# A change to a kernel

A Trainium2 kernel in Tile for eight cores. Each change is traced through the code before it is run; then its result is given, and at the end why.

## The inputs

From the reference program:

~~~python
kernel_name = 'mk_macaron_d1_jaxref_r8_f04208'
~~~

The reference program's inputs, by name, type and shape, before any split over the cores:

~~~text
L0_attn_x: bfloat16 [4, 512, 256]
L0_attn_wq_codes: bfloat16 [256, 2048]
L0_attn_wq_scales: bfloat16 [8, 2048]
L0_attn_bq: bfloat16 [2048]
L0_attn_wk_codes: bfloat16 [256, 2048]
L0_attn_wk_scales: bfloat16 [8, 2048]
L0_attn_bk: bfloat16 [2048]
L0_attn_wv_codes: bfloat16 [256, 2048]
L0_attn_wv_scales: bfloat16 [8, 2048]
L0_attn_bv: bfloat16 [2048]
L0_attn_wo_codes: bfloat16 [2048, 256]
L0_attn_wo_scales: bfloat16 [64, 256]
L0_attn_bo: bfloat16 [256]
L0_ffn_router_w: bfloat16 [64, 256]
L0_ffn_router_bias: bfloat16 [64]
L0_ffn_gate_w: bfloat16 [64, 64, 256]
L0_ffn_up_w: bfloat16 [64, 64, 256]
L0_ffn_down_w: bfloat16 [64, 256, 64]
L0_ffn_sh_gate_w: bfloat16 [2, 256, 256]
L0_ffn_sh_up_w: bfloat16 [2, 256, 256]
L0_ffn_sh_down_w: bfloat16 [2, 256, 256]
~~~

## The kernel

This version passes the check below. Parts that the changes do not touch are left out, as marked.

~~~python
from concourse import mybir, bass
from concourse.masks import make_identity
BF = mybir.dt.bfloat16
F16 = mybir.dt.float16
F32 = mybir.dt.float32
F32R = mybir.dt.float32r
AF = mybir.ActivationFunctionType
ALU = mybir.AluOpType
AX = mybir.AxisListType
GROUPS = [list(range(8))]
ALL = ("core_a", "core_b", "hbm")
SHIFT = 60.0
EPS = 1e-5
BIG = float(2 ** 20)
def input_shard_spec():
    s = {
        "L0_attn_x": (None, ALL, None),
        "L0_ffn_gate_w": (ALL, None, None),
        "L0_ffn_up_w": (ALL, None, None),
        "L0_ffn_down_w": (ALL, None, None),
    }
    for n in "qkv":
        s["L0_attn_w%s_codes" % n] = (None, ALL)
        s["L0_attn_w%s_scales" % n] = (None, ALL)
        s["L0_attn_b%s" % n] = (ALL,)
    return s
def bcast(ap, shape):
    return ap.to_broadcast(shape)
class Kernel:
    def __init__(self, tc, ins, outs, sb, ps):
        self.tc, self.nc, self.ins, self.out, self.sb, self.ps = tc, tc.nc, ins, outs[0], sb, ps
        self.n = 0
        self.todo = []
    def t(self, shape, dt, name):
        self.n += 1
        return self.sb.tile(shape, dt, name="%s_%d" % (name, self.n))
    def tf(self, shape, dt, name, tag=None):
        return self.sbf.tile(shape, dt, name=name, tag=tag or name)
    def bank(self, dt=F32):
        n = 512 if dt == F32 else 1024
        return self.ps.tile([128, n], dt, name="bank_%s" % ("a" if dt == F32 else "b"), tag="bank")
    def warm(self, n):
        p = self.bank()
        for _ in range(n):
            self.nc.tensor.matmul(p[:, :], self.idbf[:], self.wsrc[:], start=True, stop=True)
    def group(self, stream, dsts):
        assert not self.todo
        self.cm = self.tc.collective(replica_groups=GROUPS, shared_outs=dsts, sems=len(dsts), stream=stream)
        self.cc = self.cm.__enter__()
        self.todo = list(self.cc.sems)
    def exchange(self, dst, src, pattern, stream, kind="repeat"):
        if self.todo:
# ... lines 53 to 57 left out
            return
        with self.tc.collective(replica_groups=GROUPS, shared_outs=[dst], sems=1, stream=stream) as cc:
            (r,) = cc.sems
            inc = cc.remote_dma_broadcast_einops(dst, src, remote_sem=r, **{kind: pattern})
            cc.wait_inc(r, inc, acquire=[dst])
    def constants(self):
        nc = self.nc
        self.id32 = self.t([128, 128], F32, "id32")
        make_identity(nc, self.id32[:])
        self.wsrc = self.t([128, 512], BF, "wsrc")
        nc.vector.memset(self.wsrc[:], 0.0)
        self.mhalf = self.t([128, 2], F32, "mhalf")
        nc.vector.memset(self.mhalf[:], -0.5)
        self.negc = self.t([128, 1], F32, "negc")
        nc.vector.memset(self.negc[:], -SHIFT)
        self.ones = self.t([128, 128], BF, "ones")
        nc.vector.memset(self.ones[:], 1.0)
        C = self.t([128, 128], BF, "C")
        nc.vector.memset(C[:], 0.0)
        nc.vector.memset(C[0:64, 64:128], 1.0)
        blk = self.t([128, 128], BF, "blk")
        nc.vector.memset(blk[:], 0.0)
        nc.vector.memset(blk[0:64, 0:64], 1.0)
        nc.vector.memset(blk[64:128, 64:128], 1.0)
        self.dsel = self.t([128, 2, 8], F32, "dsel")
        nc.vector.memset(self.dsel[:], 0.0)
        for g in range(2):
            for q in range(4):
                nc.vector.memset(self.dsel[32 * q:32 * q + 32, g, 4 * g + q:4 * g + q + 1], 1.0)
        self.idbf = self.t([128, 128], BF, "idbf")
        nc.vector.tensor_copy(self.idbf[:], self.id32[:])
        self.id16 = self.t([128, 128], F16, "id16")
        nc.vector.tensor_copy(self.id16[:], self.id32[:])
        tri = self.t([128, 128], BF, "tri")
        nc.gpsimd.affine_select(out=tri[:], in_=blk[:], pattern=[[1, 128]], compare_op=ALU.is_gt, fill=0.0, base=0, channel_multiplier=-1)
        self.C, self.blk, self.tri = C, blk, tri
        self.iotc = self.t([128, 32, 4], BF, "iotc")
        nc.gpsimd.iota(self.iotc[:], pattern=[[1, 32], [0, 4]], base=0, channel_multiplier=0, allow_small_or_imprecise_dtypes=True)
        self.p32 = self.t([128, 1], F32, "p32")
        for q in range(4):
            nc.gpsimd.iota(self.p32[32 * q:32 * q + 32, :], pattern=[[0, 1]], base=0, channel_multiplier=1, allow_small_or_imprecise_dtypes=True)
    def constants2(self):
        self.perm = self.t([128, 4, 32], F32, "perm")
        self.np32 = self.t([128, 1], F32, "np32")
        self.nc.vector.tensor_scalar(out=self.np32[:], in0=self.p32[:], scalar1=-1.0, scalar2=None, op0=ALU.mult)
        self.nc.vector.tensor_copy(self.perm[:], self.id32[:].rearrange("p (c e) -> p e c", c=32))
    def constants3(self):
        self.sel = self.t([64, 64, 32], BF, "sel")
        self.nc.gpsimd.tensor_copy(self.sel[:], self.idbf[0:64, 0:64].unsqueeze(2).to_broadcast([64, 64, 32]))
    def load_first(self):
        nc, ins = self.nc, self.ins
        self.xb = self.t([128, 2, 256], BF, "xb")
        nc.sync.dma_start(out=self.xb[:], in_=ins["L0_attn_x"][:, :, :].rearrange("b i d -> (b i) d").rearrange("(j p) d -> p j d", p=128))
        self.rw = self.t([64, 256], BF, "rw")
        nc.sync.dma_start(out=self.rw[:], in_=ins["L0_ffn_router_w"][:, :])
        self.rbb = self.t([128, 64], BF, "rbb")
        nc.sync.dma_start(out=self.rbb[:], in_=ins["L0_ffn_router_bias"][:].unsqueeze(0).to_broadcast([128, 64]))
        self.sw = {}
        for k in ("gate", "up"):
            self.load_shared(k)
        self.sT = {}
    def load_shared(self, k):
        w = self.t([128, 4, 256], BF, "s" + k)
        self.nc.sync.dma_start(out=w[:], in_=self.ins["L0_ffn_sh_%s_w" % k][:, :, :].rearrange("s (c p) d -> p (s c) d", p=128))
        self.sw[k] = w
    def load_expert(self):
        nc, ins = self.nc, self.ins
        self.gw = self.tf([128, 4, 256], BF, "gw")
        self.uw = self.tf([128, 4, 256], BF, "uw")
        nc.vector.memset(self.gw[:, 0, 0:1], 0.0)
        for w, k in ((self.gw, "gate"), (self.uw, "up")):
            nc.sync.dma_start(out=w[:], in_=ins["L0_ffn_%s_w" % k][:, :, :].rearrange("(q e) f d -> (e f) q d", e=2))
        self.dw = self.tf([128, 2, 4, 2, 64], BF, "dw")
        for k in range(2):
            for g in range(2):
                nc.sync.dma_start(out=self.dw[:, k, :, g, :], in_=ins["L0_ffn_down_w"][4 * g:4 * g + 4, k * 128:(k + 1) * 128, :].rearrange("e p f -> p e f"))
        self.load_shared("down")
    def load_attn(self):
        nc, ins = self.nc, self.ins
        self.wc, self.ws, self.bias = {}, {}, {}
        for n in "qkv":
            c = self.t([128, 2, 256], BF, "wc" + n)
            nc.sync.dma_start(out=c[:], in_=ins["L0_attn_w%s_codes" % n][:, :].rearrange("(k p) f -> p k f", p=128))
            s = self.t([128, 2, 256], BF, "ws" + n)
            for k in range(2):
                nc.sync.dma_start(out=s[:, k, :], in_=ins["L0_attn_w%s_scales" % n][4 * k:4 * k + 4, :].unsqueeze(1).to_broadcast([4, 32, 256]))
            self.wc[n], self.ws[n] = c, s
            b = self.t([128, 2], BF, "b" + n)
            nc.sync.dma_start(out=b[:], in_=ins["L0_attn_b%s" % n][:].rearrange("(h p) -> p h", p=128), allow_slow_non_contiguous=True)
            self.bias[n] = b
        self.bvr = self.t([128, 256], BF, "bvr")
        nc.sync.dma_start(out=self.bvr[:], in_=ins["L0_attn_bv"][:].unsqueeze(0).to_broadcast([128, 256]))
        self.woc = self.tf([128, 16, 256], BF, "woc")
        nc.sync.dma_start(out=self.woc[:], in_=ins["L0_attn_wo_codes"][:, :].rearrange("(h p) d -> p h d", p=128))
        self.wos = self.tf([128, 16, 256], BF, "wos")
        for blk in range(4):
            nc.sync.dma_start(out=self.wos[32 * blk:32 * blk + 32], in_=ins["L0_attn_wo_scales"][:, :].rearrange("(h k) d -> k h d", k=4)[blk].unsqueeze(0).to_broadcast([32, 16, 256]))
        self.bob = self.t([128, 256], BF, "bob")
        nc.sync.dma_start(out=self.bob[:], in_=ins["L0_attn_bo"][:].unsqueeze(0).to_broadcast([128, 256]))
    def prep_router(self):
        nc = self.nc
        p = self.bank(BF)
        for k in range(2):
            nc.tensor.transpose(p[:, k * 64:k * 64 + 64], self.rw[:, k * 128:(k + 1) * 128], self.idbf[0:64, 0:64])
        self.rwTb = self.t([128, 2, 64], BF, "rwTb")
        nc.scalar.copy(self.rwTb[:], p[:, 0:128].rearrange("p (k e) -> p k e", k=2))
        self.rwT = self.t([128, 2, 64], F32, "rwT")
    def prep_router2(self):
        nc = self.nc
        p = self.bank()
        for k in range(2):
            nc.tensor.matmul(p[:, 0:64], self.ones[:], self.rwTb[:, k, :], start=(k == 0), stop=(k == 1))
        self.sumR = self.t([128, 64], F32, "sumR")
        nc.scalar.copy(self.sumR[:], p[:, 0:64])
        self.rb = self.t([128, 64], F32, "rb")
        nc.vector.tensor_copy(self.rb[:], self.rbb[:])
    def prep_gu(self, i):
        nc = self.nc
        if i == 0:
            self.gu = self.t([128, 2, 8, 128], BF, "gu")
        w = (self.gw, self.uw)[i]
        p = self.bank(BF)
        for q in range(4):
            for k in range(2):
                nc.tensor.transpose(p[:, (q * 2 + k) * 128:(q * 2 + k) * 128 + 128], w[:, q, k * 128:(k + 1) * 128], self.idbf[:])
        for k in range(2):
            nc.scalar.copy(
                self.gu[:, k, :, i * 64:i * 64 + 64].rearrange("p (q e) f -> p q e f", q=4),
                p[:, :].rearrange("p (q k e f) -> p q k e f", q=4, k=2, e=2)[:, :, k],
            )
    def prep_dT(self):
        nc = self.nc
        self.dT = self.t([128, 4, 256], BF, "dT")
        p = self.bank(BF)
        for e in range(4):
            for k in range(2):
                nc.tensor.transpose(p[:, (e * 2 + k) * 128:(e * 2 + k) * 128 + 128], self.dw[:, k, e].rearrange("p g f -> p (g f)"), self.idbf[:])
        nc.scalar.copy(self.dT[:].rearrange("p e d -> p (e d)"), p[:, :])
    def prep_sumW(self):
        nc = self.nc
        q0 = self.bank()
        for e in range(8):
            g, e4 = divmod(e, 4)
            for k in range(2):
                nc.tensor.matmul(q0[32 * e4:32 * e4 + 32, g * 128:g * 128 + 128], self.ones[:, 0:32], self.gu[:, k, e, :], start=(k == 0), stop=(k == 1), tile_position=(0, 32 * e4))
        self.sumW = self.t([128, 2, 128], F32, "sumW")
        nc.scalar.copy(self.sumW[:].rearrange("p g f -> p (g f)"), q0[:, 0:256])
    def prep_shared(self, key):
        nc = self.nc
        w = self.sw[key]
        o = self.t([128, 4, 256], BF, "sT" + key)
        p = self.bank(BF)
        for c in range(4):
            for k in range(2):
                nc.tensor.transpose(p[:, (c * 2 + k) * 128:(c * 2 + k) * 128 + 128], w[:, c, k * 128:(k + 1) * 128], self.idbf[:])
        if key == "down":
            for s in range(2):
                nc.scalar.copy(
                    o[:, s * 2:s * 2 + 2, :].rearrange("p k (c d) -> p k c d", c=2),
                    p[:, s * 512:(s + 1) * 512].rearrange("p (c k d) -> p k c d", c=2, k=2),
                )
        else:
            ov = o[:].rearrange("p c d -> p (c d)").rearrange("p (k c f) -> p k c f", k=2, c=4)
            nc.scalar.copy(ov, p[:, :].rearrange("p (c k f) -> p k c f", c=4, k=2))
        self.sT[key] = o
    def prep_attn(self):
        nc = self.nc
        self.W, self.WR = {}, {}
        for n in "qkv":
            w = self.t([128, 2, 256], F16, "W" + n)
            nc.vector.tensor_tensor(out=w[:], in0=self.wc[n][:], in1=self.ws[n][:], op=ALU.mult)
            self.W[n] = w
            r = self.tf([128, 2, 256], F32R, "WR" + n, tag={"q": "gw", "k": "uw", "v": "dw"}[n])
            nc.scalar.copy(r[:], w[:])
            self.WR[n] = r
        self.bf = {}
        for n in "qkv":
            b = self.t([128, 2], F32, "bf" + n)
            nc.vector.tensor_copy(b[:], self.bias[n][:])
            self.bf[n] = b
        self.bvb = self.t([128, 256], F32, "bvb")
        nc.vector.tensor_copy(self.bvb[:], self.bvr[:])
        self.bigr = self.t([128, 128], F32R, "bigr")
        nc.vector.tensor_scalar(out=self.bigr[:], in0=self.ones[:], scalar1=BIG, scalar2=None, op0=ALU.mult)
        self.tiny = self.t([128, 1], F32, "tiny")
        nc.vector.memset(self.tiny[:], 1e-33)
    def prep_wo(self):
        nc = self.nc
        self.Wo = self.t([128, 16, 256], F32R, "Wo")
        for h in range(16):
            nc.gpsimd.tensor_tensor(out=self.Wo[:, h], in0=self.woc[:, h], in1=self.wos[:, h], op=ALU.mult)
    def f_begin(self, x, first):
        self.fx, self.first = x, first
        t = self.tf
        self.f_st, self.f_mv = t([128, 2, 6], F32, "st"), t([128, 2, 2], F32, "mv")
        self.f_ve, self.f_rstd, self.f_negm = t([128, 2], F32, "ve"), t([128, 2], F32, "rstd"), t([128, 2], F32, "negm")
        self.f_xt = [t([128, 2, 128], BF if first else F32, "xt%d" % j) for j in range(2)]
        self.f_T, self.f_Lb, self.f_e = t([128, 2, 64], F32, "T"), t([128, 2, 64], F32, "Lb"), t([128, 2, 64], F32, "e")
        self.f_em, self.f_nm = t([128, 2, 64], F32, "em"), t([128, 2, 64], F32, "nm")
        self.f_m8, self.f_mx = t([128, 2, 8], F32, "m8"), t([128, 2], F32, "mx")
        self.f_nmx, self.f_ss, self.f_rs = t([128, 2], F32, "nmx"), t([128, 2], F32, "ss"), t([128, 2], F32, "rs")
        self.f_pay = [t([128, 8, 10], F32, "pay%d" % j) for j in range(2)]
        self.f_v = [t([128, 8, 10], F32, "v%d" % j) for j in range(2)]
        self.f_xall = [t([128, 8, 256], BF if first else F16, "xall%d" % j) for j in range(2)]
        self.f_x16 = t([128, 2, 256], F16, "x16")
        self.f_xT16 = t([128, 2, 256], F16, "xT16")
        self.f_hs = t([128, 4, 256], F16, "hs")
        self.f_mk = [t([128, 8, 8], BF, "mk%d" % j) for j in range(2)]
        self.f_tot = [t([128, 8], BF, "tot%d" % j) for j in range(2)]
        self.f_far = [t([128, 8, 8], F32, "far%d" % j) for j in range(2)]
        self.f_posm = [t([128, 8, 8], BF, "posm%d" % j) for j in range(2)]
        self.f_posb = [t([128, 8, 8], BF, "posb%d" % j) for j in range(2)]
        self.f_ex = [t([128, 2, 8, 10], F16, "ex%d" % j) for j in range(2)]
        self.f_oh = t([128, 16, 256], BF, "oh")
        self.f_posT = t([64, 256], BF, "posT")
        self.f_comb = t([128, 16, 256], F16, "comb")
        self.f_xo = self.t([128, 2, 256], F32, "xo") if first else t([128, 2, 256], BF, "xo2")
    def f_stats(self, j):
        nc, x = self.nc, self.fx
        nc.vector.bn_stats(out=self.f_st[:, j, :], in_=x[:, j, :])
        nc.vector.bn_aggr(out=self.f_mv[:, j, :], in_=self.f_st[:, j, :])
        nc.vector.tensor_scalar(out=self.f_ve[:, j:j + 1], in0=self.f_mv[:, j, 1:2], scalar1=EPS, scalar2=None, op0=ALU.add)
        nc.vector.tensor_scalar(out=self.f_negm[:, j:j + 1], in0=self.f_mv[:, j, 0:1], scalar1=-1.0, scalar2=None, op0=ALU.mult)
    def f_rstd_op(self, js):
        c = slice(js[0], js[-1] + 1)
        self.nc.gpsimd.tensor_tensor(out=self.f_rstd[:, c], in0=self.f_ve[:, c], in1=self.mhalf[:, c], op=ALU.pow)
    def f_send_x(self, j):
        src = self.fx[:, j, :] if self.first else self.f_x16[:, j, :]
        self.exchange(self.f_xall[j][:], src, "R p f -> S p R f", "x%d" % j)
    def f_norm16(self, j, eng=None):
        (eng or self.nc.vector).tensor_scalar(out=self.f_x16[:, j, :], in0=self.fx[:, j, :], scalar1=self.f_mv[:, j, 0:1], scalar2=self.f_rstd[:, j:j + 1], op0=ALU.subtract, op1=ALU.mult)
    def f_norm16s(self, j):
        nm = self.tf([128, 1], F32, "nmr")
        self.nc.gpsimd.tensor_tensor(out=nm[:], in0=self.f_negm[:, j:j + 1], in1=self.f_rstd[:, j:j + 1], op=ALU.mult)
        self.nc.scalar.activation(out=self.f_x16[:, j, :], in_=self.fx[:, j, :], func=AF.Identity, scale=self.f_rstd[:, j:j + 1], bias=nm[:, 0:1])
    def f_tr_x(self, j, p=None, copy=None):
        nc = self.nc
        p = p or self.bank(BF if self.first else F32)
        for k in range(2):
            nc.tensor.transpose(p[:, k * 128:(k + 1) * 128], self.fx[:, j, k * 128:(k + 1) * 128], (self.idbf if self.first else self.id32)[:])
        (copy or nc.scalar.copy)(self.f_xt[j][:].rearrange("p k n -> p (k n)"), p[:, 0:256])
    def f_router_mm(self, js):
        nc = self.nc
        self.f_pl = self.bank()
        rw = self.rwTb if self.first else self.rwT
        for j in js:
            for k in range(2):
                nc.tensor.matmul(self.f_pl[:, j * 64:j * 64 + 64], self.f_xt[j][:, k, :], rw[:, k, :], start=(k == 0), stop=(k == 1))
    def f_top(self, js):
        self.f_top_a(js)
        self.f_top_a2(js)
        self.f_top_e(js)
        self.f_top_b(js)
    def f_top_a(self, js, between=None):
        nc = self.nc
        c = slice(js[0], js[-1] + 1)
        T, Lb = self.f_T, self.f_Lb
        for j in js:
            nc.vector.scalar_tensor_tensor(out=T[:, j], in0=self.sumR[:], scalar=self.f_negm[:, j:j + 1], in1=self.f_pl[:, j * 64:j * 64 + 64], op0=ALU.mult, op1=ALU.add)
        nc.vector.tensor_reduce(out=self.f_mx[:, c], in_=T[:, c], axis=AX.X, op=ALU.max)
        if between:
            between()
        for j in js:
            nc.vector.scalar_tensor_tensor(out=Lb[:, j], in0=T[:, j], scalar=self.f_rstd[:, j:j + 1], in1=self.rb[:], op0=ALU.mult, op1=ALU.add)
        nc.vector.scalar_tensor_tensor(out=self.f_nmx[:, c], in0=self.f_mx[:, c], scalar=-1.0, in1=self.f_rstd[:, c], op0=ALU.mult, op1=ALU.mult)
    def f_top_a2(self, js):
        nc, Lb = self.nc, self.f_Lb
        for j in js:
            nc.vector.max(out=self.f_m8[:, j, :], in_=Lb[:, j, :])
        for j in js:
            nc.vector.tensor_scalar(out=self.f_nm[:, j], in0=Lb[:, j], scalar1=self.f_m8[:, j, 3:4], scalar2=-1.0, op0=ALU.is_ge, op1=ALU.add)
    def f_top_e(self, js):
        for j in js:
            self.nc.scalar.activation(out=self.f_e[:, j], in_=self.f_T[:, j], func=AF.Exp, scale=self.f_rstd[:, j:j + 1], bias=self.f_nmx[:, j:j + 1])
    def f_top_b(self, js):
        nc, Lb = self.nc, self.f_Lb
        c = slice(js[0], js[-1] + 1)
        for j in js:
            nc.vector.scalar_tensor_tensor(out=self.f_em[:, j], in0=Lb[:, j], scalar=self.f_m8[:, j, 3:4], in1=self.f_e[:, j], op0=ALU.is_ge, op1=ALU.mult, accum_out=self.f_ss[:, j:j + 1])
        nc.vector.reciprocal(self.f_rs[:, c], self.f_ss[:, c])
        for j in js:
            nc.vector.scalar_tensor_tensor(out=self.f_pay[j][:, :, 0:8], in0=self.f_em[:, j].rearrange("p (s e) -> p s e", s=8), scalar=self.f_rs[:, j:j + 1],
                                           in1=self.f_nm[:, j].rearrange("p (s e) -> p s e", s=8), op0=ALU.mult, op1=ALU.add)
    def f_pay_extra(self, j):
        nc = self.nc
        if self.first:
            nc.gpsimd.tensor_copy(self.f_pay[j][:, :, 8], self.f_rstd[:, j:j + 1].to_broadcast([128, 8]))
        nc.gpsimd.tensor_copy(self.f_pay[j][:, :, 9], self.f_negm[:, j:j + 1].to_broadcast([128, 8]))
    def f_send_r(self, j):
        self.exchange(self.f_v[j][:], self.f_pay[j][:], "R p S f -> S p R f", "r%d" % j, "rearrange")
    def f_tr_x16(self, js):
        self.f_tr_x16_mm(js)
        self.f_tr_x16_cp(js)
    def f_tr_x16_mm(self, js):
        self.f_pt = self.bank(F16)
        for j in js:
            for k in range(2):
                self.nc.tensor.transpose(self.f_pt[:, (j * 2 + k) * 128:(j * 2 + k + 1) * 128], self.f_x16[:, j, k * 128:(k + 1) * 128], self.id16[:])
    def f_tr_x16_cp(self, js, copy=None):
        for j in js:
            (copy or self.nc.vector.tensor_copy)(self.f_xT16[:, :, j * 128:(j + 1) * 128], self.f_pt[:, j * 256:(j + 1) * 256].rearrange("p (k n) -> p k n", k=2))
    def f_shared_up(self, c2, js):
        nc = self.nc
        n0, n1 = js[0] * 128, (js[-1] + 1) * 128
        n = n1 - n0
        wv = {k: self.sT[k][:].rearrange("p c d -> p (c d)").rearrange("p (k f) -> p k f", k=2) for k in ("gate", "up")}
        pgs, pus = self.bank(), self.bank()
        for pt, key in ((pgs, "gate"), (pus, "up")):
            for c in range(2):
                for k in range(2):
# ... lines 368 to 370 left out
    def s_shared_mm(self, j):
        wv = {k: self.sT[k][:].rearrange("p c d -> p (c d)").rearrange("p (k f) -> p k f", k=2) for k in ("gate", "up")}
        self.f_sh[j] = [self.bank(), self.bank()]
        for pt, key in zip(self.f_sh[j], ("gate", "up")):
            for c in range(4):
                for k in range(2):
                    self.nc.tensor.matmul(pt[:, c * 128:(c + 1) * 128], wv[key][:, k, c * 128:(c + 1) * 128], self.f_xT16[:, k, j * 128:(j + 1) * 128], start=(k == 0), stop=(k == 1))
    def s_shared_out(self, j, func):
        pg, pu = self.f_sh[j]
        self.f_sg[j], self.f_su[j] = self.tf([128, 512], F32, "ths%d" % j), self.sbr.tile([128, 512], F32, name="as%d" % j, tag="rl")
        self.nc.scalar.activation(out=self.f_sg[j][:], in_=pg[:, :], func=func)
        self.nc.scalar.activation(out=self.f_su[j][:], in_=pu[:, :], func=AF.Copy, scale=0.5)
    def s_shared_mul(self, j):
        v = [t[:].rearrange("p (c n) -> p c n", c=4) for t in (self.f_sg[j], self.f_su[j])]
        self.nc.gpsimd.tensor_tensor(out=self.f_hs[:, :, j * 128:(j + 1) * 128], in0=v[0], in1=v[1], op=ALU.mult)
# ... lines 386 to 401 left out
    def f_pos(self, j):
        self.f_pos_a(j)
        self.f_pos_mm(j)
        self.f_pos_b(j)
    def f_pos_a(self, j):
        nc = self.nc
        v, mk, tot, far = self.f_v[j], self.f_mk[j], self.f_tot[j], self.f_far[j]
        nc.vector.tensor_scalar(out=mk[:], in0=v[:, :, 0:8], scalar1=0.0, scalar2=None, op0=ALU.is_ge)
        with nc.allow_low_precision("counts of at most 8 are exact"):
            nc.vector.tensor_reduce(out=tot[:], in_=mk[:].rearrange("p r e -> p e r"), axis=AX.X, op=ALU.add)
        nc.vector.tensor_scalar(out=far[:], in0=v[:, :, 0:8], scalar1=0.0, scalar2=1000.0, op0=ALU.is_lt, op1=ALU.mult)
# ... lines 413 to 423 left out
    def f_pos_b(self, j):
        self.nc.vector.tensor_tensor(out=self.f_posm[j][:], in0=self.f_pp[:, 0:64].rearrange("p (r e) -> p r e", r=8), in1=self.f_far[j][:], op=ALU.add)
    def f_send_p(self, j):
        self.exchange(self.f_posb[j][:], self.f_posm[j][:], "R p S f -> S p R f", "p%d" % j, "rearrange")
    def f_ex_op(self, j, eng=None):
        eng, ex = eng or self.nc.vector, self.f_ex[j]
        eng.tensor_copy(ex[:, 0], self.f_v[j][:])
        eng.tensor_tensor(out=ex[:, 1], in0=self.f_v[j][:], in1=ex[:, 0], op=ALU.subtract)
    def f_onehot(self, j, i):
        self.nc.vector.tensor_tensor(
            out=self.f_oh[:, j * 8 + 4 * i:j * 8 + 4 * i + 4].rearrange("p t (g c e) -> p (t g) c e", g=2, c=32),
            in0=self.f_posm[j][:, 4 * i:4 * i + 4].rearrange("p t (g e) -> p (t g) e", g=2).unsqueeze(2).to_broadcast([128, 8, 32, 4]),
            in1=self.iotc[:].unsqueeze(1).to_broadcast([128, 8, 32, 4]), op=ALU.is_equal)
    def f_gather_begin(self, n):
        self.f_g, self.f_gi, self.f_gn = [self.bank() for _ in range(4)], 0, n
# ... lines 439 to 501 left out
        py = [self.bank(), self.bank()]
# ... lines 503 to 515 left out
    def s_begin(self, grouped=True):
        self.f_po, self.oall = [None, None], self.tf([128, 2, 8, 256], BF, "oall", tag="woc")
        self.f_yall = [self.tf([128, 8, 2, 256], F16, "yall%d" % j) for j in range(2)]
        if grouped:
            self.group("B", [self.f_xall[1][:], self.f_v[1][:], self.f_posb[1][:], self.f_yall[0][:, :, 0, :], self.f_yall[0][:, :, 1, :]])
    def s_fin_dst(self, j, b2):
        return self.oall[64 * b2:64 * b2 + 64, j]
    def s_gather_begin(self):
        self.f_g = [self.bank() for _ in range(3)]
    def s_gather(self, j, rs):
        for r in rs:
            for k in range(2):
                self.nc.tensor.matmul(self.f_g[k][:, 0:256], self.f_xall[j][:, r, k * 128:(k + 1) * 128], self.f_oh[:, j * 8 + r], start=(r == 0), stop=(r == 7))
    def s_gather_ex(self, j):
        for c in range(2):
            for r in range(8):
                self.nc.tensor.matmul(self.f_g[2][:, c * 20:c * 20 + 20], self.f_oh[:, j * 8 + r, c * 128:(c + 1) * 128], self.f_ex[j][:, :, r, :], start=(r == 0), stop=(r == 7))
    def s_xg(self, j, second=None):
        self.f_xg = self.tf([128, 2, 256], F16, "xg%d" % j)
        self.nc.scalar.copy(self.f_xg[:, 0, :], self.f_g[0][:, 0:256])
        (second or self.nc.vector.tensor_copy)(self.f_xg[:, 1, :], self.f_g[1][:, 0:256])
    def s_up(self):
        nc, xg = self.nc, self.f_xg
        self.f_pg = pg = self.bank()
        for g in range(2):
            for e4 in range(4):
                for k in range(2):
                    nc.tensor.matmul(pg[32 * e4:32 * e4 + 32, g * 128:g * 128 + 128], xg[:, k, g * 128 + e4:(g + 1) * 128:4], self.gu[:, k, 4 * g + e4, :], start=(k == 0), stop=(k == 1), tile_position=(0, 32 * e4))
    def s_exs(self):
        self.f_exs = self.tf([128, 2, 10], F32, "exs2")
        self.nc.vector.tensor_reduce(out=self.f_exs[:], in_=self.f_g[2][:, 0:40].rearrange("p (c i f) -> p c f i", c=2, i=2), axis=AX.X, op=ALU.add)
    def s_perm(self):
        self.f_pe = self.bank()
        self.nc.tensor.matmul(self.f_pe[:, 0:20], self.perm[:].rearrange("p e c -> p (e c)"), self.f_exs[:].rearrange("p g c -> p (g c)"), start=True, stop=True)
    def s_w(self):
        nc = self.nc
        wd = self.tf([128, 2, 8], F32, "wd")
        self.f_w = self.tf([128, 2], F32, "wsl")
        nc.vector.tensor_tensor(out=wd[:], in0=self.f_pe[:, 0:20].rearrange("p (g c) -> p g c", g=2)[:, :, 0:8], in1=self.dsel[:], op=ALU.mult)
        nc.vector.tensor_reduce(out=self.f_w[:], in_=wd[:], axis=AX.X, op=ALU.add)
    def s_th(self):
        self.f_th = self.tf([128, 2, 64], F32, "th")
        self.nc.scalar.activation(out=self.f_th[:], in_=self.f_pg[:, 0:256].rearrange("p (g f) -> p g f", g=2)[:, :, 0:64], func=AF.Silu)
    def s_hh(self):
        nc = self.nc
        self.f_hh = self.tf([128, 2, 64], F16, "hh2")
        nc.vector.scalar_tensor_tensor(out=self.f_hh[:], in0=self.f_th[:], scalar=0.5, in1=self.f_pg[:, 0:256].rearrange("p (g f) -> p g f", g=2)[:, :, 64:128], op0=ALU.mult, op1=ALU.mult)
    def s_tr(self):
        self.s_tr_mm()
        self.s_tr_cp()
    def s_tr_mm(self):
        self.f_ph = self.bank(F16)
        self.nc.tensor.transpose(self.f_ph[:, 0:128], self.f_hh[:].rearrange("p g f -> p (g f)"), self.id16[:])
    def s_tr_cp(self):
        self.f_hT = self.tf([128, 128], F16, "hT2")
        self.nc.vector.tensor_copy(self.f_hT[:], self.f_ph[:, 0:128])
# ... lines 572 to 588 left out
    def s_combine_shared(self, j, first=False, last=True):
        if first:
            self.f_po[j] = self.bank()
        for c in range(4):
            self.nc.tensor.matmul(self.f_po[j][:, 0:256], self.f_hs[:, c, j * 128:(j + 1) * 128], self.sT["down"][:, c, :], start=(first and c == 0), stop=(last and c == 3))
    def s_fin(self, j):
        self.f_add(j)
        for b2 in range(2):
            self.exchange(self.s_fin_dst(j, b2), self.f_xo[64 * b2:64 * b2 + 64, j, :], "R p f -> S p R f", "fin%d%d" % (j, b2))
    def f_comb_pos(self, js):
        self.f_comb_pos_mm(js)
        self.f_comb_pos_cp(js)
    def f_comb_pos_mm(self, js):
        self.f_pq = self.bank(BF)
        for j in js:
            self.nc.tensor.transpose(self.f_pq[0:64, j * 128:(j + 1) * 128], self.f_posb[j][:].rearrange("p r e -> p (r e)"), self.idbf[:])
    def f_comb_pos_cp(self, js):
        n = slice(js[0] * 128, (js[-1] + 1) * 128)
        self.nc.vector.tensor_copy(self.f_posT[:, n], self.f_pq[0:64, n])
    def f_comb_op(self, qs, js, eng="v"):
        for h in self.f_comb_sel(qs, js):
            self.f_comb_eq(h, eng)
# ... lines 611 to 623 left out
    def f_comb_eq(self, h, eng):
# ... lines 625 to 630 left out
        else:
            d = self.sbr.tile([128, 512], F32, name="dpos", tag="s1")
            nc.scalar.activation(out=d[:], in_=pr[:, :], func=AF.Abs, bias=self.np32[:, 0:1])
            nc.scalar.activation(out=out, in_=d[:].rearrange("p (q n) -> p q n", q=per), func=AF.Relu, scale=-1.0, bias=1.0)
    def f_comb_start(self):
        nc = self.nc
        self.f_po = [self.bank(), self.bank()]
        for j in range(2):
            for c in range(4):
                nc.tensor.matmul(self.f_po[j][:, 0:256], self.f_hs[:, c, j * 128:(j + 1) * 128], self.sT["down"][:, c, :], start=(c == 0), stop=False)
    def f_comb_mm(self, j, g, i=0, last=False):
        for r in range(8):
            self.nc.tensor.matmul(self.f_po[j][:, 0:256], self.f_comb[:, 2 * r + g, j * 128:(j + 1) * 128], self.f_yall[i][:, r, g, :], start=False, stop=(last and r == 7))
    def f_add(self, j):
        self.nc.vector.tensor_tensor(out=self.f_xo[:, j, :], in0=self.f_po[j][:, 0:256], in1=self.fx[:, j, :], op=ALU.add)
    def ffn1(self):
        nc = self.nc
        B = (0, 1)
# ... lines 649 to 695 left out
        def fill0():
            self.f_comb_pos(B)
            cs.extend(self.f_comb_sel((0, 6), B))
        def fill1():
            self.f_comb_eq(cs[0], "s")
        def fill2():
            self.f_comb_eq(cs[2], "v")
# ... lines 703 to 716 left out
        self.f_comb_mm(0, 1, 1, True)
        self.prep_attn()
        return self.f_xo
    def f_store(self, oall):
        nc = self.nc
        for j in range(2):
            for b2 in range(2):
                (nc.sync if b2 else nc.scalar).dma_start(out=self.out[2 * j + b2].rearrange("(r i) d -> i r d", r=8), in_=oall[b2 * 64:b2 * 64 + 64, j])
    def guard_flag(self):
        nc = self.nc
        ok = self.tf([128, 8], F32, "gok")
        cnt = self.tf([128, 1], F32, "gcnt")
        nc.vector.tensor_scalar(out=ok[:], in0=self.accR[:], scalar1=1e27, scalar2=None, op0=ALU.is_le)
        nc.vector.scalar_tensor_tensor(out=ok[:], in0=self.accP[:], scalar=1e30, in1=ok[:], op0=ALU.is_le, op1=ALU.mult, accum_out=cnt[:, 0:1])
        nc.vector.tensor_scalar(out=self.f_pay[1][:, :, 8], in0=cnt[:, 0:1].to_broadcast([128, 8]), scalar1=7.5, scalar2=None, op0=ALU.is_lt)
    def guard_sum(self):
        nc = self.nc
        col = self.tf([128, 1], BF, "gcol")
        with nc.allow_low_precision("a small count is exact"):
            nc.vector.tensor_reduce(out=col[:], in_=self.f_v[1][:, :, 8], axis=AX.X, op=ALU.add)
        p = self.bank()
        nc.tensor.matmul(p[0:1, 0:1], col[:], self.ones[:, 0:1], start=True, stop=True)
        self.flag = self.t([1, 1], mybir.dt.int32, "flag")
        nc.vector.tensor_scalar(out=self.flag[:], in0=p[0:1, 0:1], scalar1=0.5, scalar2=None, op0=ALU.is_gt)
    def exact_unit(self, b, hh):
        nc = self.nc
        Q, K, V = self.qk[b, hh, "q"], self.qk[b, hh, "k"], self.V2[b % 2]
        scale = 128.0 ** -0.5
        PT = self.sbr.tile([128, 4, 512], F32R, name="PT", tag="P")
        for q in range(4):
            c = slice(q * 128, (q + 1) * 128)
            s = self.bank()
            if b == 0:
                nc.tensor.matmul(s[:, :], Q[:, 0, c], K[:, 0, :], start=True, stop=False)
                nc.tensor.matmul(s[:, :], Q[:, 1, c], K[:, 0, :], start=False, stop=False)
                nc.tensor.matmul(s[:, :], Q[:, 0, c], K[:, 1, :], start=False, stop=True)
            else:
                nc.tensor.matmul(s[:, :], Q[:, c], K[:, :], start=True, stop=True)
            mx = self.sbr.tile([128, 4], F32, name="emx", tag="emx")
            nc.vector.tensor_reduce(out=mx[:, 0:1], in_=s[:, :], axis=AX.X, op=ALU.max)
            nc.vector.tensor_scalar(out=mx[:, 1:2], in0=mx[:, 0:1], scalar1=-scale, scalar2=None, op0=ALU.mult)
            p = self.sbr.tile([128, 512], F32, name="ep", tag="rl")
            nc.scalar.activation(out=p[:], in_=s[:, :], func=AF.Exp, scale=scale, bias=mx[:, 1:2], accum_out=mx[:, 2:3])
            nc.vector.reciprocal(mx[:, 3:4], mx[:, 2:3])
            nc.vector.tensor_scalar(out=p[:], in0=p[:], scalar1=mx[:, 3:4], scalar2=None, op0=ALU.mult)
            t = self.bank()
            for k in range(4):
                nc.tensor.transpose(t[:, k * 128:(k + 1) * 128], p[:, k * 128:(k + 1) * 128], self.id32[:])
            nc.vector.tensor_copy(PT[:, :, c], t[:, :].rearrange("p (k q) -> p k q", k=4))
        po = self.bank()
        for t in range(4):
            nc.tensor.matmul(po[:, :], V[:, t, hh, :], PT[:, t, :], start=(t == 0), stop=(t == 3))
        os_ = self.sbr.tile([128, 8, 64], F32R, name="osend", tag="osend")
        nc.vector.tensor_copy(os_[:].rearrange("p r i -> p (r i)"), po[:, :])
        self.exchange(self.orec[b // 2][:, :, hh, b % 2, :], os_[:], "R p S f -> S p R f", "o%d" % hh, "rearrange")
    def exact(self):
        B = (0, 1)
        self.orec = [self.tf([128, 8, 2, 2, 64], F32R, "orec%d" % j, tag=("woc", "wos")[j]) for j in B]
        for j in B:
            self.attn_norm(j)
        for b in range(4):
            for hh in range(2):
                self.attn_proj(b, hh)
            for hh in range(2):
                self.exact_unit(b, hh)
        for j in B:
            self.attn_out(j)
        self.f_begin(self.a_xo, False)
        self.s_begin(False)
        for j in B:
            self.f_tr_x(j)
            self.f_stats(j)
            self.f_rstd_op((j,))
        self.f_router_mm(B)
        for j in B:
            self.f_norm16(j)
            self.f_send_x(j)
            self.f_pay_extra(j)
            self.nc.gpsimd.memset(self.f_pay[j][:, :, 8], 0.0)
        self.f_top(B)
        for j in B:
            self.f_send_r(j)
        self.f_tr_x16(B)
        for c2 in range(2):
            self.f_shared_act(self.f_shared_up(c2, B))
        for j in B:
            self.f_pos(j)
            self.f_send_p(j)
            self.f_onehot(j, 0)
            self.f_onehot(j, 1)
            self.f_ex_op(j)
        self.f_comb_pos(B)
        self.f_comb_op((0, 16), B, "v")
        for j in B:
            self.s_gather_begin()
            self.s_gather(j, range(8))
            self.s_gather_ex(j)
            self.s_xg(j)
            self.s_up()
            self.s_exs()
            self.s_perm()
            self.s_th()
            self.s_w()
            self.s_hh()
            self.s_tr()
            self.s_dn(j)
            self.s_combine(j)
            self.s_combine_shared(j)
            self.s_fin(j)
        self.f_store(self.oall)
    def attn_begin(self, x):
        self.ax = x
        self.a_mv = self.tf([128, 2, 2], F32, "amv")
        self.a_st = self.tf([128, 2, 6], F32, "ast")
        self.a_rstd = self.tf([128, 2], F32, "arstd")
        self.a_ve = self.tf([128, 2], F32, "ave")
        self.a_xn = self.tf([128, 2, 256], F32, "axn")
        self.xbo = self.t([128, 2, 256], F32, "xbo")
        self.a_xo = self.t([128, 2, 256], F32, "axo")
        self.hall = [None] * 4
        self.orec = [self.tf([128, 8, 2, 2, 64], F32R, "orec%d" % j, tag=("woc", "wos")[j]) for j in range(2)]
        self.accP = self.t([128, 8], F32, "accP")
        self.accR = self.t([128, 8], F32, "accR")
        self.V2 = [self.t([128, 4, 2, 128], F32R, "V%d" % i) for i in range(2)]
        self.qk, self.P, self.sr, self.po, self.pl, self.rl = {}, {}, {}, {}, {}, {}
    def attn_stats(self, j):
        nc, x = self.nc, self.ax
        mv, rstd, xn = self.a_mv, self.a_rstd, self.a_xn
        nc.vector.bn_stats(out=self.a_st[:, j, :], in_=x[:, j, :])
        nc.vector.bn_aggr(out=mv[:, j, :], in_=self.a_st[:, j, :])
        nc.vector.tensor_scalar(out=self.a_ve[:, j:j + 1], in0=mv[:, j, 1:2], scalar1=EPS, scalar2=None, op0=ALU.add)
        nc.gpsimd.tensor_tensor(out=rstd[:, j:j + 1], in0=self.a_ve[:, j:j + 1], in1=self.mhalf[:, 0:1], op=ALU.pow)
    def attn_norm(self, j):
        nc, x = self.nc, self.ax
        mv, rstd, xn = self.a_mv, self.a_rstd, self.a_xn
        nc.vector.tensor_scalar(out=xn[:, j, :], in0=x[:, j, :], scalar1=mv[:, j, 0:1], scalar2=rstd[:, j:j + 1], op0=ALU.subtract, op1=ALU.mult)
        p = self.bank()
        for k in range(2):
            nc.tensor.transpose(p[:, k * 128:(k + 1) * 128], xn[:, j, k * 128:(k + 1) * 128], self.id32[:])
        pv = p[:, 0:256].rearrange("p (k b i) -> p k b i", k=2, b=2)
        for b2 in range(2):
            b = 2 * j + b2
            src = pv[:, :, b2, :]
            if b >= 2:
                hs = self.tf([128, 2, 64], F32R, "hsend%d" % b)
                nc.scalar.copy(hs[:], src)
                ha = self.tf([128, 2, 8, 64], F32R, "hall%d" % b, tag=("yall0", "yall1")[b - 2])
                self.exchange(ha[:], hs[:], "R p f i -> S p f R i", "h0")
                self.hall[b] = ha
                continue
            hs = [self.tf([128, 2, 64], F16, "hsend%d%d" % (l, b)) for l in range(2)]
            nc.scalar.copy(hs[0][:], src)
            if b == 1:
                nc.scalar.preload_act_table_set("natural_log_exp_and_others")
            nc.vector.tensor_tensor(out=hs[1][:], in0=src, in1=hs[0][:], op=ALU.subtract)
            ha = self.tf([128, 2, 2, 8, 64], F16, "hall%d" % b, tag=("oh", "xall1")[b])
            for l in range(2):
                self.exchange(ha[:, l], hs[l][:], "R p f i -> S p f R i", "h%d" % l)
            self.hall[b] = ha
        nc.gpsimd.tensor_tensor(out=self.xbo[:, j], in0=x[:, j], in1=self.bob[:], op=ALU.add)
    def attn_proj(self, b, hh):
        nc, ha = self.nc, self.hall[b]
        full = b < 2
        if full:
            hr = self.tf([128, 2, 256], F32R, "hr%d" % hh, tag=("ths0", "as0")[hh])
            (nc.gpsimd if b else nc.vector).tensor_tensor(
                out=hr[:].rearrange("p k (r i) -> p k r i", r=4), in0=ha[:, 0, :, hh * 4:hh * 4 + 4, :], in1=ha[:, 1, :, hh * 4:hh * 4 + 4, :], op=ALU.add)
        for n in "kq":
            p = self.bank()
            if full:
                for i in range(4):
                    nc.tensor.matmul(p[:, :], self.W[n][:, i % 2, hh * 128:(hh + 1) * 128], ha[:, i // 2, i % 2].rearrange("p r i -> p (r i)"), start=(i == 0), stop=(i == 3))
            else:
                for k in range(2):
                    nc.tensor.matmul(p[:, :], self.WR[n][:, k, hh * 128:(hh + 1) * 128], ha[:, k].rearrange("p r i -> p (r i)"), start=(k == 0), stop=(k == 1))
            bias = self.bf[n][:, hh:hh + 1]
            if b == 0:
                o = self.sbr.tile([128, 2, 512], F16, name="qk" + n, tag="qk" + n)
                nc.scalar.activation(out=o[:, 0], in_=p[:, :], func=AF.Identity, bias=bias)
                nc.vector.scalar_tensor_tensor(out=o[:, 1], in0=p[:, :], scalar=bias, in1=o[:, 0], op0=ALU.add, op1=ALU.subtract)
            else:
                o = self.sbr.tile([128, 512], F32R, name="qk" + n, tag="qk" + n)
                nc.vector.tensor_scalar(out=o[:], in0=p[:, :], scalar1=bias, scalar2=None, op0=ALU.add)
            self.qk[b, hh, n] = o
        V = self.V2[b % 2]
        p = self.bank()
        for tt in range(2):
            t = hh * 2 + tt
            if full:
                for k in range(2):
                    nc.tensor.matmul(p[:, tt * 256:(tt + 1) * 256], hr[:, k, tt * 128:(tt + 1) * 128], self.WR["v"][:, k, :], start=(k == 0), stop=(k == 1))
            else:
                for k in range(2):
                    nc.tensor.matmul(p[:, tt * 256:(tt + 1) * 256], ha[:, k, 2 * t:2 * t + 2, :].rearrange("p r i -> p (r i)"), self.WR["v"][:, k, :], start=(k == 0), stop=(k == 1))
        nc.vector.tensor_tensor(out=V[:, hh * 2:hh * 2 + 2].rearrange("p t h d -> p t (h d)"), in0=p[:, :].rearrange("p (t f) -> p t f", t=2),
                                in1=self.bvb[:].unsqueeze(1).to_broadcast([128, 2, 256]), op=ALU.add)
    def attn_scores(self, b, hh, hook=None):
        nc = self.nc
        Q, K = self.qk[b, hh, "q"], self.qk[b, hh, "k"]
        P = self.sbr.tile([128, 4, 512], F32R, name="P", tag="P")
        for t in range(4):
            s = self.bank()
            c = slice(t * 128, (t + 1) * 128)
            if b == 0:
                nc.tensor.matmul(s[:, :], K[:, 0, c], Q[:, 0, :], start=True, stop=False)
                nc.tensor.matmul(s[:, :], K[:, 0, c], Q[:, 1, :], start=False, stop=False)
                nc.tensor.matmul(s[:, :], K[:, 1, c], Q[:, 0, :], start=False, stop=True)
            else:
                nc.tensor.matmul(s[:, :], K[:, c], Q[:, :], start=True, stop=True)
            nc.scalar.activation(out=P[:, t, :], in_=s[:, :], func=AF.Exp, scale=128.0 ** -0.5, bias=self.negc[:, 0:1])
            if hook and t == 0:
                hook()
        self.P[b, hh] = P
    def attn_sum(self, b, hh):
        nc, P = self.nc, self.P[b, hh]
        s1 = self.sbr.tile([128, 512], F32, name="s1", tag="s1")
        s2 = self.sbr.tile([128, 512], F32, name="s2", tag="rl")
        sr = self.sbr.tile([128, 512], F32R, name="sr", tag="sr")
        Pf = P[:].bitcast(F32)
        nc.gpsimd.tensor_tensor(out=s1[:], in0=Pf[:, 0, :], in1=Pf[:, 1, :], op=ALU.add)
        nc.vector.tensor_tensor(out=s2[:], in0=Pf[:, 2, :], in1=Pf[:, 3, :], op=ALU.add)
        nc.vector.tensor_tensor(out=sr[:], in0=s1[:], in1=s2[:], op=ALU.add)
        self.sr[b, hh] = sr
    def attn_av(self, b, hh, ts=range(4)):
        nc, P, V = self.nc, self.P[b, hh], self.V2[b % 2]
        if ts[0] == 0:
            self.po[b, hh] = self.bank()
        for t in ts:
            nc.tensor.matmul(self.po[b, hh][:, :], V[:, t, hh, :], P[:, t, :], start=(t == 0), stop=(t == 3))
    def attn_tail(self, b, hh):
        self.attn_tail_mm(b, hh)
        self.attn_tail_a(b, hh)
        self.attn_tail_b(b, hh)
    def attn_tail_mm(self, b, hh):
        self.pl[b, hh] = pl = self.bank()
        if (b, hh) in self.sr:
            self.nc.tensor.matmul(pl[:, :], self.bigr[:], self.sr[b, hh][:], start=True, stop=True)
        else:
            for t in range(4):
                self.nc.tensor.matmul(pl[:, :], self.bigr[:], self.P[b, hh][:, t, :], start=(t == 0), stop=(t == 3))
    def attn_tail_a(self, b, hh):
        nc = self.nc
        u = b * 2 + hh
        self.rl[b, hh] = rl = self.sbr.tile([128, 512], F32, name="rl", tag="rl")
        nc.scalar.activation(out=rl[:], in_=self.pl[b, hh][:, :], func=AF.Ln, scale=1.0 / BIG, bias=self.tiny[:, 0:1], accum_out=self.accP[:, u:u + 1])
        nc.scalar.activation(out=rl[:], in_=rl[:], func=AF.Exp, scale=-1.0, accum_out=self.accR[:, u:u + 1])
    def attn_tail_b(self, b, hh):
        os_ = self.sbr.tile([128, 8, 64], F32R, name="osend", tag="osend")
        self.nc.vector.tensor_tensor(out=os_[:].rearrange("p r i -> p (r i)"), in0=self.po[b, hh][:, :], in1=self.rl[b, hh][:], op=ALU.mult)
        self.exchange(self.attn_dst(b, hh), os_[:], "R p S f -> S p R f", "o%d" % hh, "rearrange")
    def attn_dst(self, b, hh):
        return self.orec[b // 2][:, :, hh, b % 2, :]
    def attn_out(self, j):
        self.attn_out_mm(j, (0, 1))
        self.attn_out_add(j)
    def attn_out_mm(self, j, hhs):
        nc = self.nc
        if hhs[0] == 0:
            self.a_po = self.bank()
        for hh in hhs:
            for r in range(8):
                nc.tensor.matmul(self.a_po[:, 0:256], self.orec[j][:, r, hh].rearrange("p b i -> p (b i)"), self.Wo[:, 2 * r + hh, :], start=(hh == 0 and r == 0), stop=(hh == 1 and r == 7))
    def attn_out_add(self, j):
        self.nc.vector.tensor_tensor(out=self.a_xo[:, j, :], in0=self.a_po[:, 0:256], in1=self.xbo[:, j, :], op=ALU.add)
    def attention(self, x):
        self.attn_begin(x)
        self.f_add(0)
        self.attn_stats(0)
        self.f_add(1)
        self.warm(6)
        self.attn_norm(0)
        self.warm(6)
        self.attn_stats(1)
        self.attn_proj(0, 0)
        self.attn_norm(1)
        self.attn_proj(0, 1)
        for u in range(6):
            b, hh = divmod(u, 2)
            self.attn_scores(b, hh)
            self.attn_sum(b, hh)
            if u:
                self.attn_tail(*divmod(u - 1, 2))
            self.attn_proj(b + 1, hh)
            self.attn_av(b, hh)
    def tail(self):
        nc, B = self.nc, (0, 1)
        vec = nc.vector
        self.attn_scores(3, 0)
        self.attn_sum(3, 0)
        self.attn_tail_mm(2, 1)
        self.attn_tail_a(2, 1)
        self.attn_out(0)
        self.attn_tail_b(2, 1)
        self.f_begin(self.a_xo, False)
        self.group("A", [self.attn_dst(3, 0), self.f_v[0][:], self.attn_dst(3, 1), self.f_xall[0][:], self.f_posb[0][:]])
        pre = []
        self.attn_scores(3, 1, lambda: pre.append(self.bank()))
        self.f_tr_x(0, pre[0], vec.tensor_copy)
        self.f_stats(0)
        self.f_rstd_op((0,))
        self.f_pay_extra(0)
        nc.gpsimd.memset(self.f_pay[0][:, :, 8], 0.0)
        self.attn_tail_mm(3, 0)
        self.attn_tail_a(3, 0)
        self.attn_av(3, 0, range(2))
        self.f_router_mm((0,))
        self.attn_av(3, 0, range(2, 4))
        self.attn_tail_mm(3, 1)
        self.f_sh, self.f_sg, self.f_su = {}, {}, {}
        self.f_top_a((0,), lambda: self.f_norm16(0))
        self.f_top_e((0,))
        self.attn_tail_a(3, 1)
        self.f_tr_x16_mm((0,))
        self.attn_tail_b(3, 0)
        self.f_tr_x16_cp((0,))
        self.f_top_a2((0,))
        self.f_top_b((0,))
        self.f_send_r(0)
        self.attn_av(3, 1)
        self.attn_tail_b(3, 1)
        self.f_send_x(0)
        self.s_shared_mm(0)
        self.s_shared_out(0, AF.Copy)
        self.guard_flag()
        self.f_pos_a(0)
        self.attn_out_mm(1, (0,))
        self.f_pos_mm(0)
        self.f_pos_b(0)
        self.f_send_p(0)
        self.f_ex_op(0, nc.gpsimd)
        self.f_onehot(0, 0)
        self.attn_out_mm(1, (1,))
        self.s_gather_begin()
        self.attn_out_add(1)
        self.s_gather(0, range(2))
        self.f_tr_x(1)
        self.f_stats(1)
        self.f_rstd_op((1,))
        self.f_onehot(0, 1)
        self.s_gather(0, range(2, 4))
        self.f_router_mm((1,))
        self.s_gather(0, range(4, 8))
        self.f_comb_pos_mm((0,))
        self.s_begin()
        self.f_norm16s(1)
        self.f_send_x(1)
        self.f_pay_extra(1)
        self.f_tr_x16_mm((1,))
        self.s_gather_ex(0)
        self.f_top_a((1,))
        self.f_top_e((1,))
        self.s_xg(0, nc.scalar.copy)
        nc.scalar.preload_act_table_set("silu_and_others")
        self.f_top_a2((1,))
        self.f_tr_x16_cp((1,))
        self.f_top_b((1,))
        self.f_send_r(1)
        self.f_comb_pos_cp((0,))
        self.s_exs()
        self.s_up()
        self.s_shared_mm(1)
        self.s_th()
        self.s_shared_out(1, AF.Silu)
        self.f_pos_a(1)
        self.f_ex_op(1, nc.gpsimd)
        self.f_pos_mm(1)
        self.s_perm()
        c0 = self.f_comb_sel((0, 4), (0,))
        self.f_comb_eq(c0[0], "s")
        self.s_hh()
        self.f_pos_b(1)
        self.f_send_p(1)
        self.s_tr_mm()
        c = self.f_comb_sel((4, 12), (0,))
        nc.scalar.activation(out=self.f_sg[0][:], in_=self.f_sg[0][:], func=AF.Silu)
        self.s_shared_mul(0)
        self.f_onehot(1, 0)
        self.f_onehot(1, 1)
        self.s_tr_cp()
        self.s_w()
        self.s_gather_begin()
        self.s_gather(1, range(6))
        self.s_dn(0)
        self.s_shared_mul(1)
        self.f_comb_eq(c[0], "v")
        self.f_comb_eq(c[1], "v")
        self.s_gather(1, range(6, 8))
        self.s_gather_ex(1)
        self.s_xg(1)
        self.s_exs()
        c = self.f_comb_sel((12, 16), (0,))
        self.f_comb_pos_mm((1,))
        self.f_comb_pos_cp((1,))
        self.f_comb_eq(c[0], "v")
        self.s_up()
        self.s_perm()
        c = self.f_comb_sel((0, 8), (1,))
        self.s_th()
        self.s_hh()
        self.s_tr()
        self.s_w()
        self.s_combine(0, (0,), range(3))
        self.group("C", [self.f_yall[1][:, :, g, :] for g in B] + [self.s_fin_dst(j, b2) for j in B for b2 in B])
        self.s_dn(1)
        self.f_comb_eq(c[0], "v")
        self.f_comb_eq(c[1], "s")
        c = self.f_comb_sel((8, 16), (1,))
        self.f_comb_eq(c[0], "v")
        self.f_comb_eq(c[1], "s")
        self.s_combine(0, (0,), range(3, 8))
        self.s_combine(0, (1,))
        self.s_combine_shared(0, False, True)
        self.s_fin(0)
        self.s_combine_shared(1, True, False)
        self.s_combine(1, (0,), shared=True)
        self.s_combine(1, (1,), last=True, shared=True)
        self.s_fin(1)
        self.guard_sum()
        self.f_store(self.oall)
    def run(self):
        nc, tc = self.nc, self.tc
        E = mybir.EngineType
        with tc.manual_schedule(engines={E.PE, E.Activation, E.DVE, E.SP}):
            nc.scalar.preload_act_table_set("exp_and_others")
            self.load_first()
            self.constants()
            x1 = self.ffn1()
            self.prep_wo()
            self.attention(x1)
        with tc.manual_schedule(engines={E.PE, E.Activation, E.DVE, E.SP, E.Pool}):
            self.tail()
        bad = nc.values_load(self.flag[:], min_val=0, max_val=1)
        with tc.If(bad != 0):
            self.exact()
def kernel(tc, ins, outs):
    with tc.sbuf_pool(name="sb", bufs=1) as sb, tc.sbuf_pool(name="sbf", bufs=1) as sbf, tc.sbuf_pool(name="sbr", bufs=2) as sbr, tc.psum_pool(name="ps", bufs=8) as ps:
        k = Kernel(tc, ins, outs, sb, ps)
        k.sbr, k.sbf = sbr, sbf
        k.run()
~~~

## The check

Each version is built for the chip and then run in the instruction-level simulator with its race detector on. The run must end, and the outputs must be finite and agree with the reference within bounds. A version can fail by a data race, a semaphore race, a deadlock, NaN or inf, wrong values, a read of memory that it has not written, or a refusal by the build. The simulator fills memory that was never written with NaN and refuses most reads of bytes that still belong to an earlier tile. Tile gives a tile its slot at its first write; tiles of one tag take their slots in the order in which the code first writes them, while other ready work may be reordered; a deadlock over slots is found when the kernel is built. The race detector takes semaphore waits and drains, with what follows from them, as order. Queue order serves between TensorE's matmuls and transposes, except in the row-tile case below; on another engine it does not order a compute instruction's write after an earlier compute instruction's read, whatever the distance. It also counts as data races, when nothing orders them, two engines on one PSUM bank and 32-partition quadrant, reads included; two matmuls from different row tiles of one tiling mode into one bank and quadrant; and two Pool instructions in which different Q7 cores both read or both write the same 16 partitions, the cores being counted from each operand's start partition. A wait on an engine's compute instruction covers its earlier compute instructions. Most reads of SBUF or PSUM bytes last written under another tensor's name are refused, padding included.

## Change 1, to the kernel above

~~~diff
--- before.py
+++ after.py
@@ -241,10 +241,11 @@
         nc.vector.tensor_scalar(out=self.bigr[:], in0=self.ones[:], scalar1=BIG, scalar2=None, op0=ALU.mult)
         self.tiny = self.t([128, 1], F32, "tiny")
         nc.vector.memset(self.tiny[:], 1e-33)
-    def prep_wo(self):
-        nc = self.nc
-        self.Wo = self.t([128, 16, 256], F32R, "Wo")
-        for h in range(16):
+    def prep_wo(self, hs):
+        nc = self.nc
+        if 0 in hs:
+            self.Wo = self.t([128, 16, 256], F32R, "Wo")
+        for h in hs:
             nc.gpsimd.tensor_tensor(out=self.Wo[:, h], in0=self.woc[:, h], in1=self.wos[:, h], op=ALU.mult)
     def f_begin(self, x, first):
         self.fx, self.first = x, first
@@ -994,6 +995,8 @@
             b, hh = divmod(u, 2)
             self.attn_scores(b, hh)
             self.attn_sum(b, hh)
+            if u < 4:
+                self.prep_wo(range(4 * u, 4 * u + 4))
             if u:
                 self.attn_tail(*divmod(u - 1, 2))
             self.attn_proj(b + 1, hh)
@@ -1141,7 +1144,7 @@
             self.load_first()
             self.constants()
             x1 = self.ffn1()
-            self.prep_wo()
+        with tc.manual_schedule(engines={E.PE, E.Activation, E.DVE, E.SP, E.Pool}):
             self.attention(x1)
         with tc.manual_schedule(engines={E.PE, E.Activation, E.DVE, E.SP, E.Pool}):
             self.tail()
~~~

### Trace

1. The diff, in its order.
- `prep_wo(self, hs)` takes a range of heads. `self.Wo` ([128,16,256] F32R, pool `sb`) is created only when 0 is in `hs`. Each head's Pool multiply reads `self.woc[:, h]` and `self.wos[:, h]`.
- `attention`: trips u=0..3 call `prep_wo(range(4*u, 4*u+4))` between `attn_sum` and `attn_tail`.
- `run`: the early call goes. `attention(x1)` enters its own manual schedule whose engines include Pool.

2. Coverage of Wo. u=0 gives heads 0..3, u=1 gives 4..7, u=2 gives 8..11, u=3 gives 12..15. All 16 are written once. u=0 creates the tile because 0 is in the range. The first reader is `attn_out(0)` in `tail`, using `self.Wo[:, 2 * r + hh, :]` with indices 0..15. Every head is written before that read, under the same name.

3. Operand legality. The multiply is unchanged: BF inputs in SBUF, an F32R output in SBUF, Pool engine. No PSUM operand reaches Pool. Each head uses its own columns on 128 partitions. Space is unchanged apart from when tiles live.

4. Who else owns the bytes of woc and wos? `attn_begin` has `self.orec = [self.tf([128, 8, 2, 2, 64], F32R, "orec%d" % j, tag=("woc", "wos")[j]) ...]`. Pool `sbf` has `bufs=1`, so orec0 shares the single slot of woc and orec1 that of wos. The `tf` call takes no slot; the first write does.

5. First write of orec1. `attn_dst(b, hh)` returns `orec[b // 2]`, so b=2 is needed. Its first write is the exchange of unit (2,0), in the tail called at u=5. The last wos reader is at u=3. That order closes the question for wos.

6. First write of orec0. At u=0 the guard `if u:` skips the tail. At u=1 the order is scores(0,1), sum(0,1), `prep_wo(4..7)`, then `attn_tail(0,0)`. Its `attn_tail_b` ends in `self.exchange(self.attn_dst(b, hh), os_[:], ...)`, with destination orec0. Heads 8..15 of woc have not been read at this point. They are read at u=2 and u=3, later in the code.

7. Could orec0 overwrite woc early and spoil those heads? No: a tile's release depends on all its accessors, so orec0 gets its slot only after the multiply for h=15. That closes the overwrite suspicion, but leaves the exchange at u=1 waiting on a Pool instruction at u=3.

8. Can that Pool instruction run first? Earlier, Pool was not in the manual list and all of `prep_wo` preceded the first tail. Now Pool is fixed to code order. Any Pool part of the u=1 exchange (readiness of the destination, send or wait) stands ahead of `prep_wo(8..11)` and `prep_wo(12..15)`. It needs the slot of woc, which needs those two calls. That is a cycle: exchange(0,0) waits for the release of woc, the release for head 15, and head 15 for the Pool queue behind the exchange.

9. Which engine carries the exchange? The shown branch calls `remote_dma_broadcast_einops` and `cc.wait_inc` without naming an engine; lines 53 to 57 cover only the grouped case. On ACT, DVE or PE, the fixed order would also cycle: head 12 on Pool follows `attn_sum(1,1)`, which needs P(1,1) from the later PE matmuls and ACT Exp. Only if all of it sat on SP would it escape.

10. The SP case traced. `osend` has two buffers: unit 0 takes one at u=1, unit 1 the other at u=2, unit 2 needs the first back at u=3. That third write follows `prep_wo(12..15)` in code, so no further cycle arises from osend. The h exchanges are all issued in `attn_norm`, before u=0. Under that placement the exchange is late but finishes.

11. Other Pool work in fixed order. At u=0 Pool runs s1, heads 0..3, then the `hr` add for b=1, which reads `hall[1]` sent in `attn_norm(1)`. At u=1 the same with heads 4..7. The first sends go through tags oh and xall1, whose users are in ffn1 (partly left out). No new cross dependency on Wo appears here.

12. Weighing. Values, coverage and legality hold, and a race on woc is excluded by the release. The one strong fault is the inverted lifetime: orec0 is first written at u=1 while woc is needed until u=3, in a one-slot tag, with Pool and the compute engines held to code order. The expected result is a deadlock over slots found at the build. The unnamed issuing engine leaves some doubt.

Verdict before the run: it deadlocks (chance of passing: 10 in 100).

### Result

The version deadlocked.

~~~text
concourse.bass_interp.DeadlockException: Deadlock detected!
Tile orec0_819 (needed by I-1048, InstRemoteDMABroadcastHostgenTriggerAnt from kernel.py::59) is waiting for a slot of tag 'woc' of pool 'sbf' (bufs=1); all of that tag's slots are held by woc_346.
If the tiles on a line above must be live at the same time, raise bufs= for their tag or give some of them another tag.
Core 0, ins I-1049, InstRegisterAlu from kernel.py::59 deadlocked waiting for instruction I-1048, InstRemoteDMABroadcastHostgenTriggerAnt from kernel.py::59 to start in instruction I-1049
Core 0, ins I-1050, InstRemoteDMABroadcastHostgenTriggerAnt from kernel.py::61 deadlocked waiting for instruction I-1048, InstRemoteDMABroadcastHostgenTriggerAnt from kernel.py::59 to complete in instruction I-1050
Core 0, ins I-1050, InstRemoteDMABroadcastHostgenTriggerAnt from kernel.py::61 deadlocked waiting for instruction I-1049, InstRegisterAlu from kernel.py::59 to start in instruction I-1050
Core 0, ins I-1051, InstRemoteWaitInc from kernel.py::62 deadlocked waiting for instruction I-1050, InstRemoteDMABroadcastHostgenTriggerAnt from kernel.py::61 to complete in instruction I-1051
Core 0, ins I-1051, InstRemoteWaitInc from kernel.py::62 deadlocked waiting for instruction I-1048, InstRemoteDMABroadcastHostgenTriggerAnt from kernel.py::59 to start in instruction I-1051
Core 0, ins I-1053, InstTensorTensor from kernel.py::883 deadlocked waiting for instruction I-1051, InstRemoteWaitInc from kernel.py::62 to start in instruction I-1053
Core 0, ins I-1069, InstMatmult from kernel.py::908 deadlocked waiting for instruction I-1053, InstTensorTensor from kernel.py::883 to complete in instruction I-1069
Core 0, ins I-1070, InstMatmult from kernel.py::908 deadlocked waiting for instruction I-1053, InstTensorTensor from kernel.py::883 to complete in instruction I-1070
Core 0, ins I-1070, InstMatmult from kernel.py::908 deadlocked waiting for instruction I-1069, InstMatmult from kernel.py::908
~~~

## Trying a fix

Steps 6 to 8 found this fault: `orec0_819`, needed by I-1048, waits for the one `woc` slot held by `woc_346`, with heads 8..15 still unread. All 16 heads must precede `attn_tail(0, 0)`; two trips of eight need no other tag.

~~~diff
--- before.py
+++ after.py
@@ -996,6 +996,6 @@
             self.attn_scores(b, hh)
             self.attn_sum(b, hh)
-            if u < 4:
-                self.prep_wo(range(4 * u, 4 * u + 4))
+            if u < 2:
+                self.prep_wo(range(8 * u, 8 * u + 8))
             if u:
                 self.attn_tail(*divmod(u - 1, 2))
~~~

Trip 0 multiplies heads 0..7 and trip 1 heads 8..15, both ahead of the first exchange into `orec0`, so `woc` can be released before Pool reaches that send. `orec1` is first written at u=5, well after. Wo keeps 16 heads, and space is unchanged. The remaining risk is a second cycle from fixing Pool to code order in `attention`; the sums, the `hr` add and the h exchanges show none. Chance of passing: 88 in 100.

The patched version passed the check.

The pass confirms that all reads of `woc` before `attn_tail(0, 0)` remove the deadlock; the patched version was not run on a chip. It cures the fault and gives up the spread over four trips: two carry eight heads each. "All 16 heads must precede" holds only while `orec0` keeps tag `woc`. Another place for a cure, which was not tried, is that tag in the `self.orec` line of `attn_begin`; which tag is free rests on left-out lines.

## Why change 1 failed

Two rules decide it, with Pool held to code order by the manual schedule. By the check's description a tile takes its slot at its first write; by the message, with `bufs=1` it waits there as long as the earlier holder keeps the slot. In the original kernel the call `self.prep_wo()` stood in `run` before `self.attention(x1)`, so every read of `woc` came before the first write of `orec0` in code order.

On a chip. The build stops while the instructions are being ordered, so no program exists and nothing reaches a chip.

The trace in hindsight. The forecast was right, and for the real cause: steps 6 to 8 decided it.

Step 11 is false where it says "`hall[1]` sent in `attn_norm(1)`". With `b = 2 * j + b2`, `attn_norm(0)` sends b=0 and 1, and `attn_norm(1)` sends 2 and 3. The verdict does not depend on it.

Step 9 left the issuing engine open. The message makes a TensorTensor, I-1053, wait for I-1051 to start. By its place in the order this is likely the Pool `hr` add of `attn_proj(1, 1)`, so the exchange stood in Pool's order and step 10's SP case did not arise. That step's claim that the exchange "finishes" was not run. Step 11's remark on earlier users in `ffn1` rested partly on left-out lines.

To carry over. When reads of a tile are spread into a later loop and their engine is put under a manual schedule, find the first write of every tile sharing its tag. With one slot, the last old read must not wait for that write, whether through its engine's fixed order or through other instructions; where the write stands in the same fixed order, the read must come first.
